# A change to a kernel

A Trainium2 kernel in raw Bass. Each change is traced through the code before it is run; then its result is given, and at the end why.

## The inputs

From the reference program:

~~~python
kernel_name = 'mk_adaln_ffn_d2_seqx_r4_a8d453'
~~~

The reference program's inputs, by name, type and shape:

~~~text
x: float32 [16, 256, 256]
cond_1024: float32 [16, 256]
L0_cond_router_W: float32 [512, 8]
L0_cond_router_bias: float32 [8]
L0_cond_w1: float32 [256, 512]
L0_cond_w3: float32 [256, 512]
L0_cond_w2: float32 [512, 256]
L0_cond_W1e: float32 [8, 256, 256]
L0_cond_W2e: float32 [8, 256, 256]
L0_ffn_gamma: float32 [256]
L0_ffn_beta: float32 [256]
L0_ffn_w_q: float32 [2048, 256]
L0_ffn_keys: float32 [8, 64, 2, 128]
L0_ffn_key_in: float32 [4096, 256]
L0_ffn_key_out: float32 [4096, 256]
L1_cond_Wx: float32 [256, 1024]
L1_cond_Wh: float32 [256, 1024]
L1_cond_b: float32 [1024]
L1_ffn_ln1_g: float32 [256]
L1_ffn_ln1_b: float32 [256]
L1_ffn_w_qkv: float32 [256, 768]
L1_ffn_b_qkv: float32 [768]
L1_ffn_w_o: float32 [256, 256]
L1_ffn_b_o: float32 [256]
L1_ffn_ln2_g: float32 [256]
L1_ffn_ln2_b: float32 [256]
L1_ffn_gate_w: float32 [256, 8]
L1_ffn_gate_b: float32 [8]
L1_ffn_W1: float32 [8, 256, 1024]
L1_ffn_b1: float32 [8, 1024]
L1_ffn_W2: float32 [8, 1024, 256]
L1_ffn_b2: float32 [8, 256]
~~~

## The kernel

This version passes the check below. Parts that the changes do not touch are left out, as marked.

~~~python
import concourse.bass as bass
from concourse import mybir
from contextlib import ExitStack
NB, T, D = 16, 256, 256
N = NB * T
class Program:
    def __init__(self, nc, ctx):
        self.nc, self.ctx = nc, ctx
        self.q = {k: [] for k in ("tensor", "vector", "scalar", "gpsimd", "sync")}
        self.sem = {k: ctx.enter_context(nc.semaphore("s_" + k)) for k in self.q}
        self.count = {k: 0 for k in self.q}
        self.seen = {k: {} for k in self.q}
        self.nsem = 0
        self.dma_count = {}
        self.dsems = []
    def wait(self, eng, after):
        for tok in after:
            if tok is None:
                continue
            sem, v = tok
            if self.seen[eng].get(id(sem), 0) < v:
                self.seen[eng][id(sem)] = v
                self.q[eng].append(lambda e, sem=sem, v=v: e.wait_ge(sem, v))
    def op(self, eng, f, *after, sig=True):
        self.wait(eng, after)
        if not sig:
            self.q[eng].append(f)
            return None
        self.count[eng] += 1
        s = self.sem[eng]
        self.q[eng].append(lambda e: f(e).then_inc(s, 1))
        return (s, self.count[eng])
    def new_sem(self, name):
        s = self.ctx.enter_context(self.nc.semaphore(name))
        self.dma_count[id(s)] = 0
        self.dsems.append(s)
        return s
    def dma(self, eng, out, in_, sem, *after):
        self.wait(eng, after)
        self.dma_count[id(sem)] += 16
        self.q[eng].append(lambda e: e.dma_start(out, in_).then_inc(sem, 16))
        return (sem, self.dma_count[id(sem)])
    def emit(self, block):
        for name in self.q:
            def body(e, items=self.q[name]):
                for f in items:
                    f(e)
            start = {"tensor": block.tensor, "vector": block.vector, "scalar": block.scalar,
                            "gpsimd": block.gpsimd, "sync": block.sync}[name]
            start(body)
class Arena:
    def __init__(self, t, words):
        self.t, self.words, self.at = t, words, 0
    def take(self, *dims, dt=None):
        n = 1
        for d in dims:
            n *= d
        half = dt is not None and mybir.dt.size(dt) == 2
        w = (n + 1) // 2 if half else n
        w = (w + 7) // 8 * 8
        v = self.t[:, self.at:self.at + w]
        self.at += w
        assert self.at <= self.words, (self.at, self.words)
        if dt is not None:
            v = v.bitcast(dt)
        v = v[:, 0:n]
        if len(dims) == 2:
            v = v.rearrange("p (a b) -> p a b", a=dims[0])
        elif len(dims) == 3:
            v = v.rearrange("p (a b c) -> p a b c", a=dims[0], b=dims[1])
        elif len(dims) == 4:
            v = v.rearrange("p (a b c d) -> p a b c d", a=dims[0], b=dims[1], c=dims[2])
        return v
def build(nc, I, out, dbg=None):
    f32, f16, u32 = mybir.dt.float32, mybir.dt.float16, mybir.dt.uint32
    ALU, ACT, AX = mybir.AluOpType, mybir.ActivationFunctionType, mybir.AxisListType
    WORDS = 52000
    ctx = ExitStack()
    with ctx:
        P = Program(nc, ctx)
        arena = Arena(ctx.enter_context(nc.sbuf_tensor("arena", [128, WORDS], f32)), WORDS)
        ps = ctx.enter_context(nc.psum_tensor("ps", [128, 4096], f32))
        x1d = nc.dram_tensor("x1_scratch", [T, NB, D], f32, kind="Internal").ap()
        op, dma = P.op, P.dma
        take = arena.take
        def bank(b, n=1):
            return ps[:, 512 * b:512 * (b + n)]
        free = [()] * 8
        def mm(o, l, r, start, stop, *after, sig=False):
            return op("tensor", lambda e: e.matmul(o, l, r, start=start, stop=stop), *after, sig=sig)
        def tr(o, i, *after, sig=False):
            return op("tensor", lambda e: e.transpose(o, i, ident), *after, sig=sig)
        def act(o, i, fn, *after, bias=0.0, scale=1.0, acc=None):
            if acc is None:
                return op("scalar", lambda e: e.activation(o, i, fn, bias=bias, scale=scale), *after)
            return op("scalar", lambda e: e.activation(o, i, fn, bias=bias, scale=scale, accum_out=acc), *after)
        def tt(o, a, b, alu, *after):
            return op("vector", lambda e: e.tensor_tensor(o, a, b, alu), *after)
        def ts(o, a, s1, s2, o0, o1, *after):
            if o1 is None:
                return op("vector", lambda e: e.tensor_scalar(o, a, s1, None, o0), *after)
            return op("vector", lambda e: e.tensor_scalar(o, a, s1, s2, o0, o1), *after)
        def stt(o, a, s, b, o0, o1, *after):
            return op("vector", lambda e: e.scalar_tensor_tensor(o, a, s, b, o0, o1), *after)
        def cp(o, i, *after):
            return op("vector", lambda e: e.tensor_copy(o, i), *after)
        def red(o, i, alu, *after, neg=False):
            return op("vector", lambda e: e.tensor_reduce(o, i, AX.X, alu, negate=neg), *after)
        def mx8(o, i, *after):
            return op("vector", lambda e: e.max(o, i), *after)
        def ix8(o, m, v, *after):
            return op("vector", lambda e: e.max_index(o, m, v), *after)
        def recip(o, i, *after):
            return op("vector", lambda e: e.reciprocal(o, i), *after)
        def load(tile, name, *after, eng="sync"):
            s = P.new_sem("l_" + name)
            return dma(eng, tile, I[name], s, *after)
        def barrier():
            toks = [(P.sem[k], P.count[k]) for k in P.q if P.count[k]]
            for k in P.q:
                P.wait(k, toks)
        ident = take(128)
        t_id = load(ident, "ident")
        iota8 = take(8)
        t_i8 = load(iota8, "iota8")
        epst = take(1)
        t_eps = op("vector", lambda e: e.memset(epst, 1e-5))
        base = arena.at
        def finish():
            P.wait("sync", [(v, P.dma_count[id(v)]) for v in P.dsems])
            P.emit(ctx.enter_context(nc.Block()))
        xcT = take(2, N)
        after_a = arena.at
        xT = [take(2, 512) for _ in range(2)]
        s_xT = [P.new_sem(f"xT{i}") for i in range(2)]
        cT, rW, rb = take(2, 128), take(4, 8), take(8)
        t_r = [load(cT, "condT"), load(rW, "rW"), load(rb, "rb")]
        w1, w3, w2 = take(2, 512), take(2, 512), take(4, 256)
        t_xT = {}
        def load_x(s, *after):
            t_xT[s] = dma("sync", xT[s % 2], I["xT"][:, :, 512 * s:512 * (s + 1)], s_xT[s % 2], *after)
        load_x(0)
        t_w = [load(w1, "w1"), load(w3, "w3"), load(w2, "w2")]
        W1e, W2e = take(8, 2, 256), take(8, 2, 256)
        t_e = [load(W1e, "W1e"), load(W2e, "W2e")]
        load_x(1)
        TL = take(8)
        comb = take(4, 8)
        sg, sl, m8, oh = take(4, 8), take(4, 8), take(4, 8), take(2, 4, 8)
        i8 = take(4, 8, dt=u32)
        i8f, sel, dn, fl, rr = take(4, 8), take(2, 4, 8), take(4), take(4), take(4)
        sv = take(2, 4)
# ... lines 153 to 156 left out
        for k in range(2):
            t = mm(bank(0)[:, 0:8], cT[:, k, :], rW[:, 2 + k, :], k == 0, k == 1, *t_r, sig=(k == 1))
        t_TL = cp(TL, bank(0)[:, 0:8], t)
        free[0] = (t_TL,)
        t_acc_read = None
# ... lines 162 to 164 left out
        for s in range(8):
            x_ = xT[s % 2]
            for j in range(4):
                for k in range(2):
                    t = mm(bank(0)[:, 8 * j:8 * j + 8], x_[:, k, 128 * j:128 * j + 128], rW[:, k, :], k == 0, k == 1,
                           t_xT[s], *free[0], sig=(j == 3 and k == 1))
            lg = bank(0)[:, 0:32].rearrange("p (a b) -> p a b", a=4)
            t = tt(sl, lg, TL.unsqueeze(1).to_broadcast([128, 4, 8]), ALU.add, t, t_TL)
# ... lines 173 to 209 left out
            for j in range(4):
# ... lines 211 to 213 left out
                if j % 2:
                    b = 4 + j // 2
                    t_acc = act(acc[:, j - 1:j + 1, :], bank(b).rearrange("p (a b) -> p a b", a=2), ACT.Copy, t,
                                t_acc_read)
                    free[b] = (t_acc,)
            for e in range(8):
                h_ = he[e % 2]
                for c in range(2):
                    b = 2 + c
                    for k in range(2):
                        t = mm(bank(b), W1e[:, e, k, 128 * c:128 * c + 128], x_[:, k, :], k == 0, k == 1, t_e[0],
                               *free[b], sig=(k == 1))
                    t_h = act(h_[:, c, :], bank(b), ACT.Gelu, t, *t_he[e % 2])
                    free[b] = (t_h,)
                for j in range(4):
                    b = 4 + j
                    o = bank(b)[:, 0:256]
                    for c in range(2):
                        t = mm(o, h_[:, c, 128 * j:128 * j + 128], W2e[:, e, c, :], c == 0, c == 1, t_h, t_e[1],
                               *free[b], sig=(c == 1))
                    t_a = stt(acc[:, j, :], o, comb[:, j, e:e + 1], acc[:, j, :], ALU.mult, ALU.add, t, t_acc, t_comb)
                    free[b] = (t_a,)
                t_acc = t_a
# ... lines 237 to 239 left out
            for c in range(2):
                b = c
                for j in range(4):
                    t = tr(bank(b)[:, 128 * j:128 * j + 128], acc[:, j, 128 * c:128 * c + 128], t_acc, t_id, *free[b],
                           sig=(j == 3))
                o = xcT[:, c, 512 * s:512 * s + 512]
                t_x = act(o, bank(b), ACT.Copy, t, scale=1.0 / 3.0)
                free[b] = (t_x,)
                t_bn = op("vector", lambda e, c=c, s=s, o=o: e.bn_stats(st[:, c, s, :], o), t_x)
            t_acc_read = t
        mv0 = take(2, 2)
        for c in range(2):
            t = op("vector", lambda e, c=c: e.bn_aggr(mv0[:, c, :], st[:, c].rearrange("p a b -> p (a b)")), t_bn)
        barrier()
        arena.at = after_a
        ga = take(2)
        ba = take(2)
        gb = [load(ga, "gamma"), load(ba, "beta")]
        mv = take(2, 2)
        t = cp(mv, mv0, t)
        a_, b_ = take(2), take(2)
        t = act(a_, mv[:, :, 1], ACT.Sqrt, t, t_eps, bias=epst)
        t = recip(a_, a_, t)
        t = tt(a_, a_, ga, ALU.mult, t, *gb)
        t = tt(b_, mv[:, :, 0], a_, ALU.mult, t)
        t_ab = tt(b_, ba, b_, ALU.subtract, t)
        if dbg:
            s = P.new_sem("dbg0")
            dma("sync", dbg["xcT"], xcT, s)
        if dbg and dbg.get('upto') == 1:
            return finish()
        bf16 = mybir.dt.bfloat16
        Kc = take(2, 1024)
        Wx = take(2, 1024)
        W3 = take(3, 2, 1024, dt=bf16)
        lb = take(8)
        h0 = take(2, 16)
        mark = arena.at
        wq, kT, Wh = take(16, 256), take(16, 64), take(2, 1024)
        wr_ = take(2, 1024)
        t_k = [load(wq, "wq"), load(kT, "keysT")]
        t_wx = [load(Wx, "Wx"), load(Wh, "Wh"), load(lb, "lb"), load(h0, "h0T")]
        for c in range(2):
            for g in range(16):
                b = 2 * c + g // 8
                t = mm(bank(b)[:, 64 * (g % 8):64 * (g % 8) + 64], wq[:, g, 128 * c:128 * c + 128], kT[:, g, :],
                       True, True, *t_k, sig=(g % 8 == 7))
                if g % 8 == 7:
                    t_Kc = cp(Kc[:, c, 512 * (g // 8):512 * (g // 8) + 512], bank(b), t)
        t = ts(Wx[:, :, 768:1024], Wx[:, :, 768:1024], 2.0, None, ALU.mult, None, *t_wx)
        t = ts(lb[:, 6:8], lb[:, 6:8], 2.0, None, ALU.mult, None, t)
        t = ts(Wh[:, :, 0:768], Wh[:, :, 0:768], 0.5, None, ALU.mult, None, t)
        t = cp(W3[:, 0], Wh, t)
        t = tt(wr_, Wh, W3[:, 0], ALU.subtract, t)
        t = cp(W3[:, 1], wr_, t)
        t_W3 = tt(W3[:, 2], wr_, W3[:, 1], ALU.subtract, t)
        t_h0 = ts(h0, h0, 2.0, None, ALU.mult, None, t)
        barrier()
        arena.at = mark
# ... lines 299 to 302 left out
        G = take(32, 128)
        X = take(128, 64, dt=f16)
# ... lines 305 to 313 left out
        Z = take(3, 2, 64)
# ... lines 315 to 327 left out
        free = [()] * 8
        V = {"X_read": None, "G": [None] * 16, "out": [None] * 16, "xW": [None, None], "xW_read": [None, None],
             "xr": {}, "x1s": [None, None], "x1_read": [None, None]}
        NBLK = 32
        def gdense(blk, jp):
            b = 2 + jp % 2
            for i in range(2):
                for k in range(2):
                    t = mm(bank(b)[:, 128 * i:128 * i + 128], kin[:, k, 2 * jp + i, :], xcT[:, k, 128 * blk:128 * blk + 128],
                           k == 0, k == 1, t_kin, *free[b], sig=(i == 1 and k == 1))
            V["G"][jp] = act(G[:, 2 * jp:2 * jp + 2, :], bank(b)[:, 0:256].rearrange("p (a b) -> p a b", a=2), ACT.Gelu,
                             t, V["out"][jp])
            free[b] = (V["G"][jp],)
        def sim_xn(blk):
            n0 = 128 * blk
            for c in range(2):
                V["xn"] = act(xn[:, c, :], xcT[:, c, n0:n0 + 128], ACT.Identity, t_ab, V.get("xn_read"),
                              bias=b_[:, c:c + 1], scale=a_[:, c:c + 1])
        def sim_mm(h):
            for k in range(2):
                t = mm(bank(h), xn[:, k, :], Kc[:, k, 512 * h:512 * h + 512], k == 0, k == 1, V["xn"], t_Kc,
                       *free[h], sig=(k == 1))
            V["xn_read"] = V["sim"] = t
# ... lines 351 to 388 left out
            def dup(v):
                return v.unsqueeze(1).to_broadcast([128, 2, 64])
# ... lines 391 to 410 left out
        def xbuild():
            for i in range(4):
                t3 = tt(X[:, 32 * i:32 * i + 32, :], iot, xh16[:, i].unsqueeze(1).to_broadcast([128, 32, 64]),
                        ALU.is_equal, V["sp"], t_iot, V["X_read"])
                yield 1
            t3 = tt(Y12[:, 1], iot, xl16.unsqueeze(1).to_broadcast([128, 32, 64]), ALU.is_equal, V["sp"])
            yield 1
            for i in range(2):
                t3 = tt(Y12[:, i], Y12[:, 1], wv[:, i].unsqueeze(1).to_broadcast([128, 32, 64]), ALU.mult, t3)
                yield 1
            V["X"] = t3
# ... lines 422 to 434 left out
        def outmm(jp):
            for j in (2 * jp, 2 * jp + 1):
                t = mm(bank(7)[:, 0:256], G[:, j, :], kout[:, j, :], j == 0, j == 31, V["A"], t_kout, *free[7],
                       sig=(j % 2 == 1))
            V["out"][jp] = t
        def x1_add(blk):
            bb = blk % 2
            t_x1 = tt(x1[:, bb], bank(7)[:, 0:256], xr[:, bb], ALU.add, V["out"][15], V["xr"][blk], V["x1s"][bb],
                      V["x1_read"][bb])
            V["x1s"][bb] = dma("sync", x1d[8 * blk:8 * blk + 8].rearrange("t b d -> (t b) d"), x1[:, bb], s_x1[bb], t_x1)
            if blk + 2 < NBLK:
                V["xr"][blk + 2] = dma("sync", xr[:, bb, :], I["xtb"][blk + 2], s_xr[bb], t_x1)
            V["x1"] = t_x1
        def x1_tr(blk):
            bb, n0 = blk % 2, 128 * blk
            for c in range(2):
                t = tr(bank(7)[:, 256 + 128 * c:384 + 128 * c], x1[:, bb, 128 * c:128 * c + 128], V["x1"], sig=(c == 1))
            V["x1_read"][bb] = t
            V["x1T"] = act(xcT[:, :, n0:n0 + 128], bank(7)[:, 256:512].rearrange("p (a b) -> p a b", a=2), ACT.Copy, t)
            free[7] = (V["x1"], V["x1T"])
        def xw(blk, hb):
            n0 = 128 * blk
            for c in range(4):
                for k in range(2):
                    t = mm(bank(7)[:, 128 * c:128 * c + 128], Wx[:, k, 512 * hb + 128 * c:512 * hb + 128 * c + 128],
                           xcT[:, k, n0:n0 + 128], k == 0, k == 1, V["x1T"], *free[7], sig=(k == 1 and c == 3))
            o = xW[:, blk % 2, :, 4 * hb:4 * hb + 4, :]
            t = tt(o, bank(7).rearrange("p (c t b) -> p t c b", c=4, b=16),
                   lb[:, 4 * hb:4 * hb + 4].unsqueeze(1).unsqueeze(3).to_broadcast([128, 8, 4, 16]), ALU.add, t,
                   V["xW_read"][blk % 2])
            free[7] = (t,)
            V["xW"][blk % 2] = t
        L = {"h": None, "c": t_c}
        def split_h(src, n, after):
            t = cp(h3[:, n, :, 0], src, after)
            L["h1"] = t
            t = tt(hr, src, h3[:, n, :, 0], ALU.subtract, t)
            t2 = cp(h3[:, n, :, 1], hr, t)
            L["h3"] = tt(h3[:, n, :, 2], hr, h3[:, n, :, 1], ALU.subtract, t2)
# ... lines 474 to 503 left out
        def drive(gen, steps, total):
            at, every = 0.0, total / max(1, len(steps))
            steps = list(steps)
            for w in gen:
                at += w
                while steps and at >= every:
                    at -= every
                    step(steps.pop(0))
            for s_ in steps:
                step(s_)
        def run(gen):
            for _ in gen:
                pass
# ... lines 517 to 526 left out
        def iteration(blk):
# ... lines 528 to 548 left out
            for jp in range(16):
                outmm(jp)
                if more:
# ... lines 552 to 557 left out
                    if jp > ZAT:
                        next(xb, None)
                        next(xb, None)
                yield 1.74 if more else 0.9
            run(xb)
        ZAT = 9
        for blk in range(NBLK):
            drive(iteration(blk), range(8 * blk - 16, 8 * blk - 8) if blk > 1 else [], 42)
        x1_add(NBLK - 1)
        for t_ in range(8 * NBLK - 16, 8 * NBLK - 8):
# ... lines 568 to 571 left out
                xw(NBLK - 1, t_ % 8 // 4)
        for t_ in range(8 * NBLK - 8, 8 * NBLK):
            step(t_)
        t_x1s = list(V["x1s"])
        barrier()
        if dbg:
            dma("sync", dbg["hT"], xcT, P.new_sem("dbg1"))
        if dbg and dbg.get('upto') == 3:
            return finish()
        arena.at = after_a
        hall = take(32, 256)
        lnp = take(4, 2)
        wqkv, wo = take(2, 768), take(2, 256)
        bqk, msk = take(4), take(8)
        bv, bo = take(256), take(256)
        t_l = [load(lnp, "ln"), load(wqkv, "wqkv"), load(wo, "wo"), load(bqk, "bqk"), load(msk, "mask"), load(bv, "bv"),
               load(bo, "bo")]
        stt6, mv1, rstd = take(32, 6), take(32, 2), take(32)
        free = [()] * 8
        hT = xcT.rearrange("p c (t b) -> p c t b", b=16)
        for m in range(32):
            q, thf = m // 2, m % 2
            b = m % 4
            for c in range(2):
                t = tr(bank(b)[:, 128 * c:128 * c + 128], hT[:, c, 128 * thf:128 * thf + 128, q], *free[b],
                       sig=(c == 1))
            t = act(hall[:, m], bank(b)[:, 0:256], ACT.Copy, t, scale=0.5)
            free[b] = (t,)
            t = op("vector", lambda e, m=m: e.bn_stats(stt6[:, m], hall[:, m]), t)
            t = op("vector", lambda e, m=m: e.bn_aggr(mv1[:, m], stt6[:, m]), t)
        t = act(rstd, mv1[:, :, 1], ACT.Sqrt, t, t_eps, bias=epst)
        t_rstd = recip(rstd, rstd, t)
        barrier()
        arena_m = arena.at
        xh = take(2, 256)
        h1T = take(2, 256)
        qT, kT_ = [take(2, 256) for _ in range(2)], take(2, 256)
        kM = [take(16, 256) for _ in range(2)]
        vv = [take(2, 256) for _ in range(2)]
        NP = 4
        Pp = [take(2, 256) for _ in range(NP)]
        PT = [take(4, 128) for _ in range(NP)]
# ... lines 614 to 616 left out
        on, oT = take(2, 256), take(2, 256)
        free = [()] * 8
        R = {k: None for k in ("xh", "h1T", "kT", "on", "oT")}
        Q = {"q": [None, None], "k": [None, None], "v": [None, None], "S": [None, None], "PV": [None, None],
# ... lines 621 to 712 left out
        def transposes(n):
            b = 4 + n % 2
            for a in range(4):
                t = tr(bank(b)[:, 128 * a:128 * a + 128], Pp[n % NP][:, a // 2, 128 * (a % 2):128 * (a % 2) + 128], t_e[n],
                       *free[b], sig=(a == 3))
            t_tr[n] = t
            t_pt[n] = cp(PT[n % NP], bank(b).rearrange("p (a b) -> p a b", a=4), t, t_pv.get(n - NP))
            free[b] = (t_pt[n],)
        def values(n):
            sq, qb, p_ = n // 16, n // 8 % 2, n % 8
            i = sq % 2
            for a in range(4):
                h, kb = 2 * p_ + a // 2, a % 2
                t = mm(bank(6 + i)[:, 256 * qb + 16 * h:256 * qb + 16 * h + 16], PT[n % NP][:, a],
                       vv[i][:, kb, 16 * h:16 * h + 16], kb == 0, kb == 1, t_pt[n], Q["v"][i], *free[6 + i], sig=(a == 3))
            t_pv[n] = t
            if n % 16 == 15:
                Q["PV"][i] = t
        for _ in pre(0):
            pass
        NU = 16 * 16
        gp, gq = iter(()), iter(())
        for n in range(NU + 3):
            if n < NU:
                if n % 16 == 0:
                    for _ in gp:
                        pass
                    gp = pre(n // 16 + 1) if n // 16 < 15 else iter(())
                scores(n)
            if 2 <= n < NU + 2:
                transposes(n - 2)
            if n >= 3:
                values(n - 3)
                if (n - 3) % 16 == 15:
                    for _ in gq:
                        pass
                    gq = post((n - 3) // 16)
            next(gp, None)
            next(gq, None)
        for _ in gq:
            pass
        barrier()
        if dbg and dbg.get('upto') == 4:
            return finish()
        h2T = xcT
        arena.at = arena_m
        gw, gb_ = take(2, 8), take(8)
        b1, b2 = take(8, 8), take(256)
        t_g = [load(gw, "gate_w"), load(gb_, "gate_b"), load(b1, "b1"), load(b2[0:8], "b2")]
        W1 = [take(2, 1024) for _ in range(2)]
        W2 = [take(8, 256) for _ in range(2)]
        s_w = [P.new_sem(f"ew{i}") for i in range(2)]
        t_ew = {}
        def load_e(e, *after):
            dma("sync", W1[e % 2], I["W1"][:, e], s_w[e % 2], *after)
            t_ew[e] = dma("sync", W2[e % 2], I["W2"][:, e], s_w[e % 2])
        load_e(0)
        load_e(1)
        xh = [take(256) for _ in range(2)]
        lgt, mm8, ii8, ii8f = take(32, 8), take(32, 8), take(32, 8, dt=u32), take(32, 8)
        o1, o2, ew = take(32, 8), take(32, 8), take(32, 8)
        dd, g1, g2 = take(32), take(32), take(32)
        ewT = take(2, 128)
        hid = [take(8, 512) for _ in range(2)]
        free = [()] * 8
        t = act(rstd, mv1[:, :, 1], ACT.Sqrt, bias=epst)
        t_rstd = recip(rstd, rstd, t)
        t_xr2 = [None, None]
        for m in range(32):
            x_ = xh[m % 2]
            t = ts(x_, hall[:, m], mv1[:, m, 0:1], rstd[:, m:m + 1], ALU.subtract, ALU.mult, t_rstd, t_xr2[m % 2])
            b = m % 2
            for c in range(2):
                t1 = tr(bank(b)[:, 128 * c:128 * c + 128], x_[:, 128 * c:128 * c + 128], t, *free[b], sig=(c == 1))
            t_xr2[m % 2] = t1
            for c in range(2):
                t2 = act(h2T[:, c, 128 * m:128 * m + 128], bank(b)[:, 128 * c:128 * c + 128], ACT.Identity, t1,
                         bias=lnp[:, 3, c:c + 1], scale=lnp[:, 2, c:c + 1])
            free[b] = (t2,)
            for k in range(2):
                t = mm(bank(2)[:, 8 * m:8 * m + 8], h2T[:, k, 128 * m:128 * m + 128], gw[:, k], k == 0, k == 1, t2,
                       *t_g, sig=(k == 1))
        t = tt(lgt, bank(2)[:, 0:256].rearrange("p (a b) -> p a b", b=8), gb_.unsqueeze(1).to_broadcast([128, 32, 8]),
               ALU.add, t)
        for m in range(32):
            t1 = mx8(mm8[:, m], lgt[:, m], t)
        for m in range(32):
            t2 = ix8(ii8[:, m], mm8[:, m], lgt[:, m], t1)
        t = cp(ii8f, ii8, t2)
        t1 = tt(dd, mm8[:, :, 1], mm8[:, :, 0], ALU.subtract, t)
        t1 = act(g2, dd, ACT.Exp, t1)
        t1 = ts(g1, g2, 1.0, None, ALU.add, None, t1)
        t1 = recip(g1, g1, t1)
        t1 = tt(g2, g2, g1, ALU.mult, t1)
        io = iota8.unsqueeze(1).to_broadcast([128, 32, 8])
        t2 = tt(o1, ii8f[:, :, 0:1].to_broadcast([128, 32, 8]), io, ALU.is_equal, t)
        t2 = tt(o2, ii8f[:, :, 1:2].to_broadcast([128, 32, 8]), io, ALU.is_equal, t)
        t2 = tt(o1, o1, g1.unsqueeze(2).to_broadcast([128, 32, 8]), ALU.mult, t1, t2)
        t2 = tt(o2, o2, g2.unsqueeze(2).to_broadcast([128, 32, 8]), ALU.mult, t2)
        t_ewt = tt(ew, o1, o2, ALU.add, t2)
        t_er = [None, None]
        for m in range(32):
            b = m % 2
            t = tr(bank(b)[0:8, 0:128], ew[:, m], t_ewt, *free[b], sig=True)
            t = act(ewT[0:8, b], bank(b)[0:8, 0:128], ACT.Copy, t, t_er[b])
            free[b] = (t,)
            t = mm(bank(3 + b)[:, 0:256], ewT[0:8, b], b2[0:8], True, True, t, *free[3 + b], sig=True)
            t_er[b] = t
            t_y = tt(hall[:, m], bank(3 + b)[:, 0:256], hall[:, m], ALU.add, t)
            free[3 + b] = (t_y,)
        barrier()
        free = [()] * 8
        hid_read = [(), ()]
        n = 0
        for e in range(8):
            for s in range(8):
                h_ = hid[s % 2]
                for f in range(8):
                    b = n % 4
                    n += 1
                    for k in range(2):
                        t = mm(bank(b), W1[e % 2][:, k, 128 * f:128 * f + 128], h2T[:, k, 512 * s:512 * s + 512], k == 0,
                               k == 1, t_ew[e], *free[b], sig=(k == 1))
                    if f % 4 != 3:
                        t_r1 = act(h_[:, f], bank(b), ACT.Relu, t, *hid_read[s % 2], bias=b1[:, e, f:f + 1])
                        free[b] = (t_r1,)
                    else:
                        t_r2 = ts(h_[:, f], bank(b), b1[:, e, f:f + 1], 0.0, ALU.add, ALU.max, t, *hid_read[s % 2])
                        free[b] = (t_r2,)
                for j in range(4):
                    m = 4 * s + j
                    b = 4 + j
                    for f in range(8):
                        t = mm(bank(b)[:, 0:256], h_[:, f, 128 * j:128 * j + 128], W2[e % 2][:, f], f == 0, f == 7, t_r1,
                               t_r2, *free[b], sig=(f == 7))
                    t_y = stt(hall[:, m], bank(b)[:, 0:256], ew[:, m, e:e + 1], hall[:, m], ALU.mult, ALU.add, t)
                    free[b] = (t_y,)
                hid_read[s % 2] = (t,)
            if e + 2 < 8:
                load_e(e + 2, t)
        xi = [take(256) for _ in range(4)]
        s_i = [P.new_sem(f"xi{i}") for i in range(4)]
        s_o = [P.new_sem(f"xo{i}") for i in range(4)]
        t_o = [None] * 4
        for m in range(32):
            q, thf = m // 2, m % 2
            i = m % 4
            t = dma("sync", xi[i], x1d[128 * thf:128 * thf + 128, q, :], s_i[i], t_o[i], *t_x1s)
            t = tt(xi[i], xi[i], hall[:, m], ALU.add, t, t_y)
            t_o[i] = dma("sync", out[q, 128 * thf:128 * thf + 128, :], xi[i], s_o[i], t)
        finish()
def layout(i):
    import numpy as np
    def kp(a, k):
        return np.ascontiguousarray(a.reshape(k, 128, *a.shape[1:]).swapaxes(0, 1))
    def rep(a):
        return np.ascontiguousarray(np.broadcast_to(a.reshape(1, -1), (128, a.size)))
    x = i["x"]
    cond = i["cond_1024"]
    cT = kp(np.ascontiguousarray(cond.T), 2)
    d = {
        "xT": kp(np.ascontiguousarray(x.transpose(2, 1, 0)).reshape(256, N), 2),
        "xtb": np.ascontiguousarray(x.transpose(1, 0, 2)).reshape(32, 128, 256),
        "condT": np.ascontiguousarray(np.tile(cT, (1, 1, 8))),
        "h0T": cT,
        "rW": kp(i["L0_cond_router_W"], 4),
        "rb": rep(i["L0_cond_router_bias"]),
        "w1": kp(i["L0_cond_w1"], 2), "w3": kp(i["L0_cond_w3"], 2), "w2": kp(i["L0_cond_w2"], 4),
        "W1e": np.ascontiguousarray(i["L0_cond_W1e"].reshape(8, 2, 128, 256).transpose(2, 0, 1, 3)),
        "W2e": np.ascontiguousarray(i["L0_cond_W2e"].reshape(8, 2, 128, 256).transpose(2, 0, 1, 3)),
        "gamma": np.ascontiguousarray(i["L0_ffn_gamma"].reshape(2, 128).T),
        "beta": np.ascontiguousarray(i["L0_ffn_beta"].reshape(2, 128).T),
        "wq": kp(i["L0_ffn_w_q"], 16),
        "keysT": np.ascontiguousarray(i["L0_ffn_keys"].transpose(3, 2, 0, 1).reshape(128, 16, 64)),
        "kinT": np.ascontiguousarray(i["L0_ffn_key_in"].reshape(128, 32, 2, 128).transpose(3, 2, 1, 0)),
        "kout": i["L0_ffn_key_out"].reshape(128, 32, 256),
        "Wx": kp(i["L1_cond_Wx"], 2), "Wh": kp(i["L1_cond_Wh"], 2),
        "lb": np.ascontiguousarray(i["L1_cond_b"].reshape(8, 128).T),
        "ln": np.ascontiguousarray(np.stack([i["L1_ffn_ln1_g"], i["L1_ffn_ln1_b"], i["L1_ffn_ln2_g"], i["L1_ffn_ln2_b"]])
                                   .reshape(4, 2, 128).transpose(2, 0, 1)),
        "wqkv": kp(i["L1_ffn_w_qkv"], 2),
        "bqk": np.ascontiguousarray(i["L1_ffn_b_qkv"][:512].reshape(4, 128).T),
        "bv": rep(i["L1_ffn_b_qkv"][512:]),
        "wo": kp(i["L1_ffn_w_o"], 2), "bo": rep(i["L1_ffn_b_o"]),
        "gate_w": kp(i["L1_ffn_gate_w"], 2), "gate_b": rep(i["L1_ffn_gate_b"]),
        "W1": np.ascontiguousarray(i["L1_ffn_W1"].reshape(8, 2, 128, 1024).transpose(2, 0, 1, 3)),
        "b1": np.ascontiguousarray(i["L1_ffn_b1"].reshape(8, 8, 128).transpose(2, 0, 1)),
        "W2": np.ascontiguousarray(i["L1_ffn_W2"].reshape(8, 8, 128, 256).transpose(2, 0, 1, 3)),
        "b2": i["L1_ffn_b2"],
        "ident": np.eye(128, dtype=np.float32),
        "iota8": np.tile(np.arange(8, dtype=np.float32), (128, 1)),
        "iota32": np.ascontiguousarray(np.broadcast_to(np.arange(32, dtype=np.float16)[None, :, None], (128, 32, 64))),
        "mask": (np.arange(128)[:, None] // 16 == np.arange(8)[None, :]).astype(np.float32),
    }
    return d
def kernel(**inputs):
    import numpy as np
    import concourse.bacc as bacc
    from concourse.bass_utils import run_bass_kernel_spmd
    nc = bacc.Bacc("TRN2", target_bir_lowering=False, num_devices=1)
    arrays, ins = {}, {}
    for name, a in layout({k: np.asarray(v) for k, v in inputs.items()}).items():
        a = np.ascontiguousarray(a)
        arrays[f"in_{name}"] = a
        ins[name] = nc.dram_tensor(f"in_{name}", a.shape, mybir.dt.from_np(a.dtype), kind="ExternalInput").ap()
    out = nc.dram_tensor("out_0", (NB, T, D), mybir.dt.float32, kind="ExternalOutput").ap()
    build(nc, ins, out)
    r = run_bass_kernel_spmd(nc, [arrays], core_ids=[0])
    return r.results[0]["out_0"]
~~~

## The check

Each version is built for the chip and then run in the instruction-level simulator with its race detector on. The run must end, and the outputs must be finite and agree with the reference within bounds. A version can fail by a data race, a semaphore race, a deadlock, NaN or inf, wrong values, a read of memory that it has not written, or a refusal by the build. The simulator fills memory that was never written with NaN and refuses most reads of bytes that still belong to an earlier tile.

## Change 1, to the kernel above

~~~diff
--- before.py
+++ after.py
@@ -74,15 +74,23 @@
 def build(nc, I, out, dbg=None):
     f32, f16, u32 = mybir.dt.float32, mybir.dt.float16, mybir.dt.uint32
     ALU, ACT, AX = mybir.AluOpType, mybir.ActivationFunctionType, mybir.AxisListType
-    WORDS = 52000
+    WORDS = 53200
     ctx = ExitStack()
     with ctx:
         P = Program(nc, ctx)
         arena = Arena(ctx.enter_context(nc.sbuf_tensor("arena", [128, WORDS], f32)), WORDS)
         ps = ctx.enter_context(nc.psum_tensor("ps", [128, 4096], f32))
         x1d = nc.dram_tensor("x1_scratch", [T, NB, D], f32, kind="Internal").ap()
+        x2d = nc.dram_tensor("x2_scratch", [32, 128, D], f32, kind="Internal").ap()
+        xsd = nc.dram_tensor("xs_scratch", [9216, D], f32, kind="Internal").ap()
+        ysd = nc.dram_tensor("ys_scratch", [9216, D], f32, kind="Internal").ap()
         op, dma = P.op, P.dma
         take = arena.take
+        def take_at(at, *dims, dt=None):
+            keep, arena.at = arena.at, at
+            v = take(*dims, dt=dt)
+            arena.at = keep
+            return v
         def bank(b, n=1):
             return ps[:, 512 * b:512 * (b + n)]
         free = [()] * 8
@@ -126,6 +134,11 @@
         epst = take(1)
         t_eps = op("vector", lambda e: e.memset(epst, 1e-5))
         base = arena.at
+        zt = take_at(WORDS - 2304, 2304)
+        t_z = op("gpsimd", lambda e: e.memset(zt, 0.0))
+        s_z = P.new_sem("zero")
+        for i in range(8):
+            t_zero = dma("scalar", xsd.rearrange("(p n) d -> p (n d)", p=128)[:, 2304 * i:2304 * i + 2304], zt, s_z, t_z)
         def finish():
             P.wait("sync", [(v, P.dma_count[id(v)]) for v in P.dsems])
             P.emit(ctx.enter_context(nc.Block()))
@@ -250,6 +263,8 @@
         mv0 = take(2, 2)
         for c in range(2):
             t = op("vector", lambda e, c=c: e.bn_aggr(mv0[:, c, :], st[:, c].rearrange("p a b -> p (a b)")), t_bn)
+        for k in P.q:
+            P.wait(k, [t_zero])
         barrier()
         arena.at = after_a
         ga = take(2)
@@ -581,6 +596,7 @@
         arena.at = after_a
         hall = take(32, 256)
         lnp = take(4, 2)
+        qkv_at = arena.at
         wqkv, wo = take(2, 768), take(2, 256)
         bqk, msk = take(4), take(8)
         bv, bo = take(256), take(256)
@@ -754,30 +770,40 @@
         barrier()
         if dbg and dbg.get('upto') == 4:
             return finish()
-        h2T = xcT
-        arena.at = arena_m
+        NBK = 72
+        Wr1, Wr2 = take_at(arena_m, 8, 2048), take_at(arena_m + 16384, 8, 2048)
+        s_w = [P.new_sem(f"ew{i}") for i in range(2)]
+        for e in range(8):
+            t_w1 = dma("sync", Wr1[:, e], I["W1"][:, e].rearrange("p a b -> p (a b)"), s_w[0])
+            t_w2 = dma("sync", Wr2[:, e], I["W2"][:, e].rearrange("p a b -> p (a b)"), s_w[1])
+        arena.at = qkv_at
         gw, gb_ = take(2, 8), take(8)
         b1, b2 = take(8, 8), take(256)
-        t_g = [load(gw, "gate_w"), load(gb_, "gate_b"), load(b1, "b1"), load(b2[0:8], "b2")]
-        W1 = [take(2, 1024) for _ in range(2)]
-        W2 = [take(8, 256) for _ in range(2)]
-        s_w = [P.new_sem(f"ew{i}") for i in range(2)]
-        t_ew = {}
-        def load_e(e, *after):
-            dma("sync", W1[e % 2], I["W1"][:, e], s_w[e % 2], *after)
-            t_ew[e] = dma("sync", W2[e % 2], I["W2"][:, e], s_w[e % 2])
-        load_e(0)
-        load_e(1)
+        tri, ones = take(128), take(128)
+        i72 = take(72)
+        t_g = [load(gw, "gate_w", eng="scalar"), load(gb_, "gate_b", eng="scalar"), load(b1, "b1", eng="scalar"),
+               load(b2[0:8], "b2", eng="scalar"), load(tri, "tri", eng="scalar"), load(i72, "iota72", eng="scalar")]
+        t_one = op("vector", lambda e: e.memset(ones, 1.0))
+        slot, g12, eid = take(2, 32, dt=u32), take(2, 32), take(72, dt=u32)
+        assert arena.at <= qkv_at + 2048
+        arena.at = base
         xh = [take(256) for _ in range(2)]
+        h2 = [take(2, 128) for _ in range(2)]
         lgt, mm8, ii8, ii8f = take(32, 8), take(32, 8), take(32, 8, dt=u32), take(32, 8)
-        o1, o2, ew = take(32, 8), take(32, 8), take(32, 8)
-        dd, g1, g2 = take(32), take(32), take(32)
+        o1, o2, oo, ew = take(32, 8), take(32, 8), take(32, 8), take(32, 8)
+        dd = take(32)
         ewT = take(2, 128)
-        hid = [take(8, 512) for _ in range(2)]
+        cum, tot, pre_ = take(32, 8), take(32, 8), take(32, 8)
+        cnt8, cntu, nb8, end8 = take(8), take(8, dt=u32), take(8), take(8)
+        cmp_ = take(72, 8)
+        sf = take(2, 32)
+        eidf = take(72)
+        xb = [take(256) for _ in range(4)]
+        assert arena.at <= after_a
         free = [()] * 8
         t = act(rstd, mv1[:, :, 1], ACT.Sqrt, bias=epst)
         t_rstd = recip(rstd, rstd, t)
-        t_xr2 = [None, None]
+        t_xr2, t_h2r = [None, None], [None, None]
         for m in range(32):
             x_ = xh[m % 2]
             t = ts(x_, hall[:, m], mv1[:, m, 0:1], rstd[:, m:m + 1], ALU.subtract, ALU.mult, t_rstd, t_xr2[m % 2])
@@ -786,12 +812,12 @@
                 t1 = tr(bank(b)[:, 128 * c:128 * c + 128], x_[:, 128 * c:128 * c + 128], t, *free[b], sig=(c == 1))
             t_xr2[m % 2] = t1
             for c in range(2):
-                t2 = act(h2T[:, c, 128 * m:128 * m + 128], bank(b)[:, 128 * c:128 * c + 128], ACT.Identity, t1,
+                t2 = act(h2[b][:, c], bank(b)[:, 128 * c:128 * c + 128], ACT.Identity, t1, t_h2r[b],
                          bias=lnp[:, 3, c:c + 1], scale=lnp[:, 2, c:c + 1])
             free[b] = (t2,)
             for k in range(2):
-                t = mm(bank(2)[:, 8 * m:8 * m + 8], h2T[:, k, 128 * m:128 * m + 128], gw[:, k], k == 0, k == 1, t2,
-                       *t_g, sig=(k == 1))
+                t = mm(bank(2)[:, 8 * m:8 * m + 8], h2[b][:, k], gw[:, k], k == 0, k == 1, t2, *t_g, sig=(k == 1))
+            t_h2r[b] = t
         t = tt(lgt, bank(2)[:, 0:256].rearrange("p (a b) -> p a b", b=8), gb_.unsqueeze(1).to_broadcast([128, 32, 8]),
                ALU.add, t)
         for m in range(32):
@@ -799,67 +825,185 @@
         for m in range(32):
             t2 = ix8(ii8[:, m], mm8[:, m], lgt[:, m], t1)
         t = cp(ii8f, ii8, t2)
-        t1 = tt(dd, mm8[:, :, 1], mm8[:, :, 0], ALU.subtract, t)
+        io = iota8.unsqueeze(1).to_broadcast([128, 32, 8])
+        t2 = tt(o1, ii8f[:, :, 0:1].to_broadcast([128, 32, 8]), io, ALU.is_equal, t)
+        t2 = tt(o2, ii8f[:, :, 1:2].to_broadcast([128, 32, 8]), io, ALU.is_equal, t)
+        t_oo = tt(oo, o1, o2, ALU.add, t2)
+        oof = oo.rearrange("p a b -> p (a b)")
+        t = mm(bank(3)[:, 0:256], tri, oof, True, True, t_oo, sig=True)
+        t3 = mm(bank(4)[:, 0:256], ones, oof, True, True, t_oo, t_one, sig=True)
+        g1, g2 = g12[:, 0], g12[:, 1]
+        t1 = tt(dd, mm8[:, :, 1], mm8[:, :, 0], ALU.subtract, t_oo)
         t1 = act(g2, dd, ACT.Exp, t1)
+        t_cum = cp(cum, bank(3)[:, 0:256].rearrange("p (a b) -> p a b", b=8), t)
+        t_tot = cp(tot, bank(4)[:, 0:256].rearrange("p (a b) -> p a b", b=8), t3)
+        for e in range(8):
+            t = op("vector", lambda v, e=e: v.tensor_tensor_scan(pre_[:, :, e], ones[:, 0:32], tot[:, :, e], 0.0, ALU.mult,
+                                                                 ALU.add), t_tot, t_one)
+        t = ts(cnt8, pre_[:, 31, :], 127.0, None, ALU.add, None, t)
+        t = cp(cntu, cnt8, t)
+        t = ts(cntu, cntu, 7, None, ALU.logical_shift_right, None, t)
+        t = cp(nb8, cntu, t)
+        t_end = op("vector", lambda v: v.tensor_tensor_scan(end8, ones[:, 0:8], nb8, 0.0, ALU.mult, ALU.add), t)
+        t = tt(nb8, end8, nb8, ALU.subtract, t_end)
+        t = ts(nb8, nb8, 128.0, None, ALU.mult, None, t)
+        t = tt(pre_, pre_, tot, ALU.subtract, t)
+        t = tt(cum, cum, pre_, ALU.add, t)
+        t = tt(cum, cum, nb8.unsqueeze(1).to_broadcast([128, 32, 8]), ALU.add, t)
+        for i, o_ in enumerate((o1, o2)):
+            t2 = tt(pre_, cum, o_, ALU.mult, t)
+            t = red(sf[:, i], pre_, ALU.add, t2)
+        t_slot = cp(slot, sf, t)
+        t = tt(cmp_, end8.unsqueeze(1).to_broadcast([128, 72, 8]), i72.unsqueeze(2).to_broadcast([128, 72, 8]), ALU.is_le,
+               t_slot)
+        t = red(eidf, cmp_, ALU.add, t)
+        t = ts(eidf, eidf, 7.0, None, ALU.min, None, t)
+        t_eid = cp(eid, eidf, t)
         t1 = ts(g1, g2, 1.0, None, ALU.add, None, t1)
         t1 = recip(g1, g1, t1)
         t1 = tt(g2, g2, g1, ALU.mult, t1)
-        io = iota8.unsqueeze(1).to_broadcast([128, 32, 8])
-        t2 = tt(o1, ii8f[:, :, 0:1].to_broadcast([128, 32, 8]), io, ALU.is_equal, t)
-        t2 = tt(o2, ii8f[:, :, 1:2].to_broadcast([128, 32, 8]), io, ALU.is_equal, t)
-        t2 = tt(o1, o1, g1.unsqueeze(2).to_broadcast([128, 32, 8]), ALU.mult, t1, t2)
+        t2 = tt(o1, o1, g1.unsqueeze(2).to_broadcast([128, 32, 8]), ALU.mult, t1)
         t2 = tt(o2, o2, g2.unsqueeze(2).to_broadcast([128, 32, 8]), ALU.mult, t2)
         t_ewt = tt(ew, o1, o2, ALU.add, t2)
+        s_i = [P.new_sem(f"xi{i}") for i in range(4)]
+        s_o = [P.new_sem(f"xo{i}") for i in range(4)]
+        s_sc = P.new_sem("scatter")
         t_er = [None, None]
+        t_o = [None] * 4
+        t_sc = None
         for m in range(32):
-            b = m % 2
+            t_n = ts(xh[m % 2], hall[:, m], mv1[:, m, 0:1], rstd[:, m:m + 1], ALU.subtract, ALU.mult, t_rstd, *t_xr2)
+            b, i = m % 2, m % 4
+            q, thf = m // 2, m % 2
             t = tr(bank(b)[0:8, 0:128], ew[:, m], t_ewt, *free[b], sig=True)
             t = act(ewT[0:8, b], bank(b)[0:8, 0:128], ACT.Copy, t, t_er[b])
             free[b] = (t,)
-            t = mm(bank(3 + b)[:, 0:256], ewT[0:8, b], b2[0:8], True, True, t, *free[3 + b], sig=True)
+            t = mm(bank(5 + b)[:, 0:256], ewT[0:8, b], b2[0:8], True, True, t, *free[5 + b], *t_g, sig=True)
             t_er[b] = t
-            t_y = tt(hall[:, m], bank(3 + b)[:, 0:256], hall[:, m], ALU.add, t)
-            free[3 + b] = (t_y,)
+            t_x = dma("scalar", xb[i], x1d[128 * thf:128 * thf + 128, q, :], s_i[i], t_o[i])
+            t = tt(xb[i], bank(5 + b)[:, 0:256], xb[i], ALU.add, t, t_x)
+            free[5 + b] = (t,)
+            t = tt(xb[i], xb[i], hall[:, m], ALU.add, t)
+            t_o[i] = dma("scalar", x2d[m], xb[i], s_o[i], t)
+            t = cp(hall[:, m], xh[m % 2], t, t_n)
+            for k in range(2):
+                P.wait("gpsimd", (t, t_slot, t_zero))
+                P.dma_count[id(s_sc)] += 16
+                P.q["gpsimd"].append(lambda e, m=m, k=k: e.indirect_dma_start(
+                    xsd, bass.IndirectOffsetOnAxis(ap=slot[:, k, m:m + 1], axis=0), hall[:, m], None).then_inc(s_sc, 16))
+        t_sc = (s_sc, P.dma_count[id(s_sc)])
+        t_x2 = list(t_o)
+        for k in P.q:
+            P.wait(k, [t_sc, *t_x2])
         barrier()
+        arena.at = base
+        Wb1, Wb2 = [take(2, 1024) for _ in range(2)], [take(8, 256) for _ in range(2)]
+        assert arena.at <= after_a
+        arena.at = after_a
+        NX = 4
+        xs = [take(256) for _ in range(NX)]
+        hb = [take(2, 128) for _ in range(2)]
+        hid = [take(8, 128) for _ in range(2)]
+        yb = [take(256) for _ in range(NX)]
+        bb1 = [take(8) for _ in range(2)]
+        assert arena.at <= after_a + 8192
+        s_xs = [P.new_sem(f"xs{i}") for i in range(NX)]
+        s_y = [P.new_sem(f"y{i}") for i in range(NX)]
         free = [()] * 8
-        hid_read = [(), ()]
-        n = 0
-        for e in range(8):
-            for s in range(8):
-                h_ = hid[s % 2]
-                for f in range(8):
-                    b = n % 4
-                    n += 1
-                    for k in range(2):
-                        t = mm(bank(b), W1[e % 2][:, k, 128 * f:128 * f + 128], h2T[:, k, 512 * s:512 * s + 512], k == 0,
-                               k == 1, t_ew[e], *free[b], sig=(k == 1))
-                    if f % 4 != 3:
-                        t_r1 = act(h_[:, f], bank(b), ACT.Relu, t, *hid_read[s % 2], bias=b1[:, e, f:f + 1])
-                        free[b] = (t_r1,)
-                    else:
-                        t_r2 = ts(h_[:, f], bank(b), b1[:, e, f:f + 1], 0.0, ALU.add, ALU.max, t, *hid_read[s % 2])
-                        free[b] = (t_r2,)
-                for j in range(4):
-                    m = 4 * s + j
-                    b = 4 + j
-                    for f in range(8):
-                        t = mm(bank(b)[:, 0:256], h_[:, f, 128 * j:128 * j + 128], W2[e % 2][:, f], f == 0, f == 7, t_r1,
-                               t_r2, *free[b], sig=(f == 7))
-                    t_y = stt(hall[:, m], bank(b)[:, 0:256], ew[:, m, e:e + 1], hall[:, m], ALU.mult, ALU.add, t)
-                    free[b] = (t_y,)
-                hid_read[s % 2] = (t,)
-            if e + 2 < 8:
-                load_e(e + 2, t)
-        xi = [take(256) for _ in range(4)]
-        s_i = [P.new_sem(f"xi{i}") for i in range(4)]
-        s_o = [P.new_sem(f"xo{i}") for i in range(4)]
-        t_o = [None] * 4
+        E = {"xs": {}, "xsr": [None] * NX, "w": {}, "w1r": [None, None], "w2r": [None, None], "br": [None, None],
+             "hb": {}, "hbr": [None, None], "hid": {}, "hidr": [None, None], "y": [None] * NX}
+        def xs_load(n):
+            E["xs"][n] = dma("sync", xs[n % NX], xsd[128 * n:128 * n + 128, :], s_xs[n % NX], E["xsr"][n % NX], t_sc)
+        def copies(n):
+            i = n % 2
+            P.wait("gpsimd", (t_w1, t_w2, t_eid, E["w1r"][i], E["w2r"][i], E["br"][i]))
+            hold = {}
+            def first(e):
+                r = e.value_load(eid[0:1, n:n + 1], min_val=0, max_val=7)
+                hold["r"] = r
+                return e.tensor_copy(Wb1[i].rearrange("p a b -> p (a b)").unsqueeze(1), Wr1[:, bass.ds(r, 1)])
+            op("gpsimd", first)
+            op("gpsimd", lambda e: e.tensor_copy(bb1[i].unsqueeze(1), b1[:, bass.ds(hold["r"], 1)]))
+            E["w"][n] = op("gpsimd", lambda e: e.tensor_copy(Wb2[i].rearrange("p a b -> p (a b)").unsqueeze(1),
+                                                             Wr2[:, bass.ds(hold["r"], 1)]))
+        def head(n):
+            i = n % 2
+            for c in range(2):
+                t = tr(bank(i)[:, 128 * c:128 * c + 128], xs[n % NX][:, 128 * c:128 * c + 128], E["xs"][n], *free[i],
+                       sig=(c == 1))
+            E["xsr"][n % NX] = t
+            for c in range(2):
+                E["hb"][n] = act(hb[i][:, c], bank(i)[:, 128 * c:128 * c + 128], ACT.Identity, t, E["hbr"][i],
+                                 bias=lnp[:, 3, c:c + 1], scale=lnp[:, 2, c:c + 1])
+            free[i] = (E["hb"][n],)
+        def up(n):
+            i = n % 2
+            for f in range(8):
+                b = 2 + 2 * i + f // 4
+                o = bank(b)[:, 128 * (f % 4):128 * (f % 4) + 128]
+                for k in range(2):
+                    t = mm(o, Wb1[i][:, k, 128 * f:128 * f + 128], hb[i][:, k], k == 0, k == 1, E["w"][n], E["hb"][n],
+                           *free[b], sig=(k == 1))
+                if f == 3:
+                    for g in range(4):
+                        t1 = ts(hid[i][:, g], bank(b)[:, 128 * g:128 * g + 128], bb1[i][:, g:g + 1], 0.0, ALU.add, ALU.max,
+                                t, E["hidr"][i])
+                    free[b] = (t1,)
+                if f == 7:
+                    for g in range(4):
+                        t2 = act(hid[i][:, 4 + g], bank(b)[:, 128 * g:128 * g + 128], ACT.Relu, t, E["hidr"][i],
+                                 bias=bb1[i][:, 4 + g:5 + g])
+                    free[b] = (t2,)
+            E["w1r"][i] = E["hbr"][i] = t
+            E["br"][i] = t2
+            E["hid"][n] = (t1, t2)
+        def down(n):
+            i = n % 2
+            o = bank(6 + i)[:, 0:256]
+            for f in range(8):
+                t = mm(o, hid[i][:, f], Wb2[i][:, f], f == 0, f == 7, *E["hid"][n], *free[6 + i], sig=(f == 7))
+            E["w2r"][i] = E["hidr"][i] = t
+            t = cp(yb[n % NX], o, t, E["y"][n % NX])
+            free[6 + i] = (t,)
+            E["y"][n % NX] = dma("sync", ysd[128 * n:128 * n + 128, :], yb[n % NX], s_y[n % NX], t)
+        for n in range(3):
+            xs_load(n)
+        copies(0)
+        copies(1)
+        head(0)
+        for n in range(NBK + 1):
+            if n < NBK:
+                if n + 1 < NBK:
+                    head(n + 1)
+                up(n)
+            if n:
+                down(n - 1)
+            if n and n + 1 < NBK:
+                copies(n + 1)
+            if n + 3 < NBK:
+                xs_load(n + 3)
+        t_ys = list(E["y"])
+        NG = 4
+        ya = [take(2, 256) for _ in range(NG)]
+        xo = [take(256) for _ in range(NG)]
+        s_g = [P.new_sem(f"g{i}") for i in range(NG)]
+        s_x2 = [P.new_sem(f"x2{i}") for i in range(NG)]
+        s_out = [P.new_sem(f"out{i}") for i in range(NG)]
+        t_gr, t_out = [None] * NG, [None] * NG
         for m in range(32):
             q, thf = m // 2, m % 2
-            i = m % 4
-            t = dma("sync", xi[i], x1d[128 * thf:128 * thf + 128, q, :], s_i[i], t_o[i], *t_x1s)
-            t = tt(xi[i], xi[i], hall[:, m], ALU.add, t, t_y)
-            t_o[i] = dma("sync", out[q, 128 * thf:128 * thf + 128, :], xi[i], s_o[i], t)
+            i = m % NG
+            for k in range(2):
+                P.wait("gpsimd", (t_gr[i], *t_ys))
+                P.dma_count[id(s_g[i])] += 16
+                P.q["gpsimd"].append(lambda e, m=m, k=k, i=i: e.indirect_dma_start(
+                    ya[i][:, k], None, ysd, bass.IndirectOffsetOnAxis(ap=slot[:, k, m:m + 1], axis=0)).then_inc(s_g[i], 16))
+            t_y = (s_g[i], P.dma_count[id(s_g[i])])
+            t = dma("sync", xo[i], x2d[m], s_x2[i], t_out[i], *t_x2)
+            t = stt(xo[i], ya[i][:, 0], g12[:, 0, m:m + 1], xo[i], ALU.mult, ALU.add, t, t_y)
+            t = stt(xo[i], ya[i][:, 1], g12[:, 1, m:m + 1], xo[i], ALU.mult, ALU.add, t)
+            t_gr[i] = t
+            t_out[i] = dma("sync", out[q, 128 * thf:128 * thf + 128, :], xo[i], s_out[i], t)
         finish()
 def layout(i):
     import numpy as np
@@ -900,6 +1044,8 @@
         "W2": np.ascontiguousarray(i["L1_ffn_W2"].reshape(8, 8, 128, 256).transpose(2, 0, 1, 3)),
         "b2": i["L1_ffn_b2"],
         "ident": np.eye(128, dtype=np.float32),
+        "tri": np.triu(np.ones((128, 128), np.float32), 1),
+        "iota72": np.tile(np.arange(72, dtype=np.float32), (128, 1)),
         "iota8": np.tile(np.arange(8, dtype=np.float32), (128, 1)),
         "iota32": np.ascontiguousarray(np.broadcast_to(np.arange(32, dtype=np.float16)[None, :, None], (128, 32, 64))),
         "mask": (np.arange(128)[:, None] // 16 == np.arange(8)[None, :]).astype(np.float32),
~~~

### Trace

1. Hunks in order.
- `WORDS` 52000 to 53200; new DRAM scratch `x2d`, `xsd`, `ysd`; helper `take_at`.
- `zt` in the last 2304 words, GpSimd memset, eight ScalarE DMAs zero `xsd` on `s_z`.
- All engines wait on `t_zero` before the first barrier.
- `qkv_at` recorded.
- Last phase: resident `Wr1`, `Wr2` at `arena_m`; small tiles at `qkv_at` and `base`; `h2[b]` with `t_h2r`.
- Routing: banks 3 and 4, `tri`, `ones`, scans, `slot`, `eid`.
- Scatter loop: `xh`, `xb`, banks 0/1 and 5/6, `s_i`, `s_o`, `s_sc`.
- Block pipeline `copies/head/up/down`, banks 0 to 7, `s_xs`, `s_y`.
- Gather loop: `ya`, `xo`, `s_g`, `s_x2`, `s_out`. Layout gains `tri`, `iota72`.

2. Space. The arena is 53200 × 4 = 212800 bytes per partition. The Trainium skill, page "SBUF — State Buffer", gives about 208 KiB usable: 224 KiB − 16 KiB = 212992 bytes. The margin is thin, and no other SBUF tensor is printed, so it fits on that figure.

3. Offsets. `base` = 128+8+8 = 144; `after_a` = 8336. `hall` ends at 16528, `lnp` at 16536 = `qkv_at`. Then 1536+512+8+8+256+256+192+64+32 = 2864, so `arena_m` = 19400. `Wr2` ends at 19400+32768 = 52168 ≤ 53200. Tiles at `qkv_at`: 16+8+64+256+128+128+72+64+64+72 = 872 ≤ 2048, below `mv1` and `rstd`. Tiles at `base`: 1024 + 2048 + 32 + 256 + 768 + 32 + 576 + 64 + 72 + 1024 = 5896 ≤ 8192. `Wb1`+`Wb2` = 8192 exactly, which meets the assert. Pipeline tiles take 1024+512+2048+1024+16 = 4624, and `ya`, `xo` add 3072: 7696, inside the old `hall`, so `lnp`, `slot`, `g12`, `b1` survive.

4. `zt` covers words 50896 to 53199. The printed first-phase tiles end near 8336+2048+300+3072+8192+400 ≈ 22400, with lines 153 to 156 left out. The zero DMAs wait on `t_z`; `t_zero` is (`s_z`, 128), the full count of eight DMAs, and every engine waits on it before later phases reuse those words. `xsd` has 9216×256/128 = 18432 = 8×2304 elements per partition, fully written.

5. Gate loop. `h2[b]` is written after `t_h2r[b]`, the matmul that read it two trips earlier. `xh` reuse waits on `t_xr2`. `t_g` is waited on by TensorE; VectorE reads `gb_` after a TensorE token issued behind those waits, which orders it. `tri` is read on TensorE, which has seen its load; `i72` is covered through the same chain. Bank 3 and bank 4 are read by `cp` after their own matmul tokens.

6. Routing values. `cum` counts earlier partitions, `pre_ - tot` earlier tiles, `nb8*128` the expert start. 8192 assignments give at most 64+7 = 71 blocks, within 72, so `slot` < 9216 and is unique. `eid` is clamped to 7. `t_cum` is never named, but later VectorE waits on higher `s_vector` counts cover it.

7. How does the kernel order same-engine hazards? `op` adds a wait for each token, also on the issuing engine, and `seen` records the highest count waited for. The passing code threads tokens through VectorE chains, and also names write-after-read tokens for buffers VectorE read earlier, such as `V["x1_read"]` across engines. The Bass notes list same-engine waits as often required because of deep pipelines, so each VectorE reuse is checked next.

8. Scatter loop, `xh[m % 2]`. Let trip m give VectorE counts c+1 (`t_n`), c+2, c+3 (the two `tt`), c+4 (`cp(hall[:, m], xh[m % 2], t, t_n)`). `cp` of trip 0 reads `xh[0]`. In trip 1 the second `tt` waits on the first `tt` of trip 1, a count above trip 0's `cp`. Trip 2's `ts` into `xh[0]` is issued after that wait, so the reuse is ordered. `cp` waits on `t`, the `tt` that read `hall[:, m]`. `xb[i]` is reloaded after `t_o[i]`. `x1d` is read without `t_x1s`; the `x1d` stores are DMAs that `barrier()` does not count. They completed before `x1_add` of blk+2 for blk ≤ 29 only; the stores of blk 30 and 31 (rows 240 to 255) have tokens `V["x1s"]` that the original waited on through `*t_x1s` in the removed final loop.

9. Does anything else order those last two stores? `t_x1s = list(V["x1s"])` is now unused in the printed lines. `barrier()` uses only `P.sem[k]`. Later `load` DMAs on the sync queue use other semaphores, and the Trainium skill, page "DMA: Bandwidth & Descriptors", states that completion is not FIFO per issuing engine and that a DMA reading what an earlier DMA wrote must wait on its semaphore. The new read is `dma("scalar", xb[i], x1d[128 * thf:128 * thf + 128, q, :], s_i[i], t_o[i])`. At m = 1: thf = 1, q = 0, i = 1, `t_o[1]` is None; it reads rows 128 to 255, including 240 to 255. `s_x1[0]` and `s_x1[1]` at their final counts are waited on only in `finish()`. `x1_tr` waits on `V["x1"]` only, and the barrier covers it. Lines 568 to 571, `step`, `iteration`, `pre` and `post` are partly left out; on the printed lines no wait joins the store of blk 30 or 31 to this read. That is an unordered DRAM write and read on every schedule.

10. Scatter DMAs: GpSimd waits on `cp`, `t_slot`, `t_zero`; both DMAs only read `hall[:, m]` and write distinct rows. `s_sc` is waited on at its total, 1024.

11. Pipeline, `bb1[i]`. `up(n)` reads it on VectorE (`t1`) and ScalarE (`t2`), and `E["br"][i] = t2` alone. `copies(n+1)` follows `down(n-1)` and waits on `E["w2r"][i]`, a matmul that waited on `*E["hid"][n-1]` = (t1, t2), so both readers are covered. In `up`, `t1` waits on the f = 3 matmul of bank 2+2i while f ≥ 4 goes to the next bank; no collision. `hid[i]` reuse waits on `hidr`. `xs_load(n+3)` into slot (n+3)%4 waits on `xsr` from `head(n-1)`. `Wb1`, `Wb2` overwrite `xb` after the barrier and `t_x2`.

12. Register-indexed GpSimd copies touch SBUF only; whether `bass.ds` on that operand, the uint32 shift and the strided scan build is something the Trainium skill does not say.

13. Gather loop: `s_g[i]` is waited on at the count of both gathers, and the next pair waits on `t_gr[i]`; `t_ys` holds the final counts of all four `s_y`, and each earlier store was awaited by `cp` into `yb`.

14. Weighing. The dropped `*t_x1s` leaves the read of `x1d` rows 240 to 255 at m = 1 unordered against the last two stores, regardless of timing, and it comes before the pipeline. A build refusal (a thin SBUF margin, new operand forms) would come earlier but is not shown by any line. The forecast is a data race on `x1_scratch`.

Verdict before the run: it fails with a data race (chance of passing: 10 in 100).

### Result

The version passed the check.

## Why change 1 passed

A near version failed with a data race:

~~~text
RaceCondition: Single-core race (core 0)
WRITE(arena) without proper synchronization with prior op READ(arena) that updates scatter to 608, but this WRITE only waited on scatter >= 0. The prior op is SDMA packets on SWDGE queue 0 (qPoolDynamic) engines 0,1,2,3,4,5,6,7,8,9,10,11,12,13,14,15 (#37 on engine 0).
Prior Instruction I-51563 :  PL DMACopy out=[dt.float32@xs_scratch_set:[[256, 9216], [1, 256]]] in=[dt.float32@arena_set+12944:[[53200, 128], [1, 256]], dt.uint32@arena_set+17258:[[53200, 128], [1, 1]], R[Pool_last_index_51561]] queue=qPoolDynamic mode=Copy oob_is_err=True cce_op=AluOpType.bypass single_packet=False ant_dge_precooked=False  update:S[scatter]+=16
[cut]
~~~

From that version to this one:

~~~diff
--- before.py
+++ after.py
@@ -894,4 +894,6 @@
         t_sc = (s_sc, P.dma_count[id(s_sc)])
         t_x2 = list(t_o)
+        for k in P.q:
+            P.wait(k, [t_sc, *t_x2])
         barrier()
         arena.at = base
@@ -943,12 +945,14 @@
                     t = mm(o, Wb1[i][:, k, 128 * f:128 * f + 128], hb[i][:, k], k == 0, k == 1, E["w"][n], E["hb"][n],
                            *free[b], sig=(k == 1))
-                if f < 4:
-                    t1 = ts(hid[i][:, f], o, bb1[i][:, f:f + 1], 0.0, ALU.add, ALU.max, t, E["hidr"][i])
-                    if f == 3:
-                        free[b] = (t1,)
-                else:
-                    t2 = act(hid[i][:, f], o, ACT.Relu, t, E["hidr"][i], bias=bb1[i][:, f:f + 1])
-                    if f == 7:
-                        free[b] = (t2,)
+                if f == 3:
+                    for g in range(4):
+                        t1 = ts(hid[i][:, g], bank(b)[:, 128 * g:128 * g + 128], bb1[i][:, g:g + 1], 0.0, ALU.add, ALU.max,
+                                t, E["hidr"][i])
+                    free[b] = (t1,)
+                if f == 7:
+                    for g in range(4):
+                        t2 = act(hid[i][:, 4 + g], bank(b)[:, 128 * g:128 * g + 128], ACT.Relu, t, E["hidr"][i],
+                                 bias=bb1[i][:, 4 + g:5 + g])
+                    free[b] = (t2,)
             E["w1r"][i] = E["hbr"][i] = t
             E["br"][i] = t2
~~~

The near version broke at the reuse of `hall` after the scatter, because `barrier()` counts only `P.sem[k]` and no DMA semaphore.

The message names a scatter raising `scatter` to 608 = 38×16, so m = 18, k = 1. Its source, 12944 = 8336 + 18×256, is `hall[:, 18]`. After `arena.at = after_a`, `xs`, `hb`, `hid` and `yb` take 4608 words, so `bb1[0]` starts at 12944. The unnamed write is likely GpSimd's copy into `bb1[0]` in `copies(0)`. The line `P.wait(k, [t_sc, *t_x2])` makes every engine wait for all 1024 first. The rule comes from the message: an overwrite must be ordered after the DMA that reads those bytes, here by a wait on its semaphore.

The `x1d` read lost `*t_x1s`, which protected it in the passing kernel. It is likely ordered by the `t_l` loads, issued on the sync queue after the last two stores. The Trainium skill, page "DMA: Bandwidth & Descriptors", states that an engine's semaphore increment lands only after that engine's earlier writes, and that 128 partitions use all 16 engines. A full count on such a load therefore covers the stores, and a later `barrier()` carries that to ScalarE. The waits on `t_l` are not printed, and this chain in isolation is not run. The pass settles nothing about the chip.

The trace in hindsight. Step 9 went wrong: "That is an unordered DRAM write and read on every schedule." It assumed that only a wait on `s_x1` could order the stores. It took the page's not-FIFO warning but missed that the example there is a later DMA on one engine, and it missed the strongly ordered increment in the same paragraph.

The printed `t_l` loads follow the stores on the sync queue and span 128 partitions. The passing kernel reads `lnp` in its last phase with no printed wait, so those loads are likely awaited earlier. That made the race doubtful, and step 14's "regardless of timing" was unsupported.

Steps 3 and 10 placed the pipeline tiles over `hall` and noted the 1024 wait, but never tied the two together. Step 7's example is off: `V["x1_read"]` marks a TensorE read. The offsets recount correctly, and the message's 12944 and 17258 confirm them. The trace named no second data race. The second hunk of the repair, which delays the reads of a bank until its last matmul, does not touch the scatter, and the message does not concern it.

To carry over. When a change drops a wait on a DMA store, check whether a later 16-engine DMA on the same queue has been awaited at its full count before calling it a race. When tiles are placed over a DMA's source after a barrier that counts only engine semaphores, check that every writer is ordered after that DMA's completion, for example by a wait on its semaphore or on a later 16-engine DMA on the same queue at its full count.
